# A change to a kernel

A Trainium2 kernel in raw Bass for eight cores. Each change is traced through the code before it is run; then its result is given, and at the end why.

## The inputs

From the reference program:

~~~python
kernel_name = 'mk_recurrent_d1_jaxref_1024_c9f6b4'
~~~

The reference program's inputs, by name, type and shape, before any split over the cores:

~~~text
L0_attn_x: float32 [8, 2048, 1024]
L0_attn_Wq: float32 [1024, 1024]
L0_attn_Wk: float32 [1024, 1024]
L0_attn_Wv: float32 [1024, 1024]
L0_attn_Wg: float32 [1024, 1024]
L0_attn_Wo_r: float32 [1024, 1024]
L0_attn_a_r: float32 [1024]
L0_attn_b_r: float32 [1024]
L0_attn_Wqkv: float32 [3072, 1024]
L0_attn_Wo_o: float32 [1024, 1024]
L0_attn_a_o: float32 [1024]
L0_attn_b_o: float32 [1024]
L0_ffn_w_gate: float32 [4096, 1024]
L0_ffn_w_up: float32 [4096, 1024]
L0_ffn_w_down: float32 [1024, 4096]
~~~

## The kernel

This version passes the check below. Parts that the changes do not touch are left out, as marked.

~~~python
import math
import contextlib
import numpy as np
import ml_dtypes
import concourse.bass as bass
import concourse.mybir as mybir
from concourse.bass_utils import run_bass_kernel_spmd
F32 = mybir.dt.float32
BF16 = mybir.dt.bfloat16
F16 = mybir.dt.float16
AX = mybir.AxisListType.X
ALU = mybir.AluOpType
ACT = mybir.ActivationFunctionType
N, D, NT, ND = 2048, 1024, 16, 8
HR, HO, HP, INNER = 8, 16, 8, 4096
# ... lines 16 to 31 left out
class Builder:
    def __init__(self):
# ... lines 34 to 38 left out
        self.x_d = dr("x", [N, D])
# ... lines 40 to 56 left out
        self.xn_h = ds("xn_h", [N, D])
        self.g_h = ds("g_h", [N, D])
        self.z_h = [ds("z_h0", [N, D]), ds("z_h1", [N, D])]
# ... lines 60 to 63 left out
    def build(self):
        nc = self.nc
        with contextlib.ExitStack() as es:
            E = es.enter_context
# ... lines 68 to 89 left out
            def _(sy):
                for src, dst in ((self.idn_d, self.midn), (self.idn16_d, self.id16)):
                    sy.dma_start(out=dst[:], in_=src).then_inc(self.cst, 16)
# ... lines 93 to 146 left out
class Prep:
    RING, LOADS = 40, 8
    def __init__(self, bld, es):
        nc = bld.nc
        self.bld = bld
        E = es.enter_context
        sb = lambda n, s, dt=F32: E(nc.sbuf_tensor("p_" + n, s, dt))
        sem = lambda n: E(nc.semaphore("p_" + n))
# ... lines 155 to 158 left out
        self.jk = [sb(f"jk{i}", [128, D], BF16) for i in range(2)]
# ... lines 160 to 170 left out
    def src(self, t):
# ... lines 172 to 176 left out
    def done(self, eng):
        for k in range(4):
            eng.wait_ge(self.st[k], 16 * (NTILE // 4))
    def sp(self, sy):
        for i in range(NTILE):
# ... lines 182 to 185 left out
            sy.dma_start(out=self.w[i % self.RING][:], in_=self.src(i)).then_inc(
# ... lines 187 to 210 left out
        ve.reduce_sum(out=self.tot[:, c:c + 1], in_=self.asum[:, b:b + cnt],
                      axis=AX).then_inc(self.tot_s)
        ve.wait_ge(self.pm_s, c + 1)
        self.dv.inc(ve.tensor_scalar(out=self.bld.wsc[:, c:c + 1], in0=self.pm[:, c:c + 1],
                                     scalar1=1.0 / (cnt * 128 * D), scalar2=1e-5,
                                     op0=ALU.mult, op1=ALU.max))
        ve.wait_ge(self.dv.h, self.dv.n)
        ve.tensor_scalar_mul(out=self.thr[:, c:c + 1], in0=self.bld.wsc[:, c:c + 1], scalar1=0.5)
        self.dv.inc(ve.tensor_scalar_mul(out=self.thr[:, 16 + c:17 + c],
                                         in0=self.bld.wsc[:, c:c + 1], scalar1=-0.5))
# ... lines 221 to 228 left out
        ve.tensor_scalar(out=self.lt[j % 3][:], in0=self.w[j % self.RING][:],
                         scalar1=self.thr[:, 16 + c:17 + c], scalar2=None,
                         op0=ALU.is_lt).then_inc(self.lt_s)
# ... lines 232 to 246 left out
    def act(self, se):
        i = 0
        for j in range(NTILE):
            while i < self.ahead[j]:
# ... lines 251 to 253 left out
                se.activation(out=self.jk[i % 2][:], in_=self.w[i % self.RING][:], func=ACT.Abs,
# ... lines 255 to 259 left out
            se.activation(out=self.stg[j % 4][:], in_=self.pt[j % 3][:],
                          func=ACT.Identity).then_inc(self.ev)
class Bit:
    def bit_init(self, bld, es, pre):
        nc = bld.nc
        self.bld, self.nc, self.pre = bld, nc, pre
        E = es.enter_context
        sb = lambda n, s, dt=F32: E(nc.sbuf_tensor(pre + n, s, dt))
        sem = lambda n: E(nc.semaphore(pre + n))
        self.sb, self.sem = sb, sem
        self.hs = sb("hs", [128, 2, NT])
        self.mx = sb("mx", [128, NT])
        self.mn = sb("mn", [128, NT])
        self.t2 = sb("t2", [128, 4])
        self.gm = sb("gm", [128, 8])
        self.gp = sb("gp", [128, 4])
        self.mm_ = sb("mm_", [128, NT])
        self.mt1 = sb("mt1", [128, NT])
        self.mc = sb("mc", [128, NT])
        self.rec = sb("rec", [128, NT])
        self.stA = sb("stA", [128, NT])
        self.stB = sb("stB", [128, NT])
        self.rq = sb("rq", [128, NT])
        self.so = sb("so", [128, NT])
        self.bst = [sb(f"bst{i}", [128, 2, 6]) for i in range(2)]
        self.mv = [sb(f"mv{i}", [128, 2]) for i in range(2)]
        self.iv = [sb(f"iv{i}", [128, 4]) for i in range(2)]
        self.half = bld.half
        self.qz, self.tq, self.tev = sem("qz"), sem("tq"), sem("tev")
        self.hst, self.gst, self.gv, self.gpw, self.ab = (
            sem("hst"), sem("gst"), sem("gv"), sem("gpw"), sem("ab"))
        self.mm, self.e2 = sem("mm"), sem("e2")
        self.mvs, self.ivs, self.us, self.th, self.sq = (
            sem("mvs"), sem("ivs"), sem("us"), sem("th"), sem("sq"))
        self.pl = Ch(es, nc, pre + "pl")
        self.dv = Ch(es, nc, pre + "dv")
    def dvw(self, ve, inst):
        self.dv.inc(inst)
        ve.wait_ge(self.dv.h, self.dv.n)
    def plw(self, ge, inst):
        self.pl.inc(inst)
        ge.wait_ge(self.pl.h, self.pl.n)
    def pe_stat(self, te, k):
        te.wait_ge(self.hst, k)
        te.matmul(self.pS[0][:, 0:2], self.bld.onem[:], self.t2[:, 0:2],
                  start=True, stop=True).then_inc(self.gst)
    def dve_stat(self, ve, k, cw, r_out):
        gm, mean = self.gm, self.gm[:, 0:1]
        ve.wait_ge(self.gst, k)
        self.dvw(ve, ve.tensor_copy(out=gm[:, 0:2], in_=self.pS[0][:, 0:2]))
        self.dvw(ve, ve.scalar_tensor_tensor(out=gm[:, 2:3], in0=mean, scalar=mean, in1=gm[:, 1:2],
                                             op0=ALU.mult, op1=ALU.subtract))
        ve.tensor_scalar(out=gm[:, 3:4], in0=gm[:, 2:3], scalar1=-1.0, scalar2=1e-5,
                         op0=ALU.mult, op1=ALU.add).then_inc(self.gv)
        ve.tensor_scalar_mul(out=gm[:, 4:5], in0=mean, scalar1=-1.0)
        self.dvw(ve, ve.tensor_scalar(out=self.mt1[:], in0=self.mn[:], scalar1=mean, scalar2=-1.0,
                                      op0=ALU.subtract, op1=ALU.mult))
        self.dvw(ve, ve.scalar_tensor_tensor(out=self.mm_[:], in0=self.mx[:], scalar=mean,
                                             in1=self.mt1[:], op0=ALU.subtract, op1=ALU.max))
        ve.wait_ge(self.gpw, k)
        self.dvw(ve, ve.tensor_scalar_max(out=self.mc[:], in0=self.mm_[:], scalar1=self.gp[:, 2:3]))
        self.dvw(ve, ve.reciprocal(out=self.rec[:], in_=self.mc[:]))
        self.dvw(ve, ve.tensor_scalar_mul(out=self.stA[:], in0=self.rec[:], scalar1=127.0))
        ve.tensor_scalar(out=self.stB[:], in0=self.stA[:], scalar1=gm[:, 4:5], scalar2=1536.0,
                         op0=ALU.mult, op1=ALU.add).then_inc(self.ab)
        self.dvw(ve, ve.tensor_scalar(out=r_out, in0=self.mc[:], scalar1=self.gp[:, 1:2],
                                      scalar2=cw, op0=ALU.mult, op1=ALU.mult))
    def pool_stat(self, ge, k):
        ge.wait_ge(self.gv, k)
        self.plw(ge, ge.tensor_tensor(out=self.gp[:, 0:1], in0=self.gm[:, 3:4],
                                      in1=self.half[:, 0:1], op=ALU.pow))
        ge.tensor_tensor(out=self.gp[:, 1:2], in0=self.gm[:, 3:4],
                         in1=self.half[:, 1:2], op=ALU.pow)
        ge.tensor_scalar(out=self.gp[:, 2:3], in0=self.gp[:, 0:1], scalar1=1e-5, scalar2=None,
                         op0=ALU.mult).then_inc(self.gpw)
    def pool_inv(self, ge, e):
        s = e % 2
        ge.wait_ge(self.mvs, e + 1)
        self.plw(ge, ge.tensor_tensor(out=self.iv[s][:, 0:1], in0=self.mv[s][:, 1:2],
                                      in1=self.half[:, 0:1], op=ALU.pow))
        self.plw(ge, ge.tensor_scalar(out=self.iv[s][:, 1:2], in0=self.iv[s][:, 0:1],
                                      scalar1=math.sqrt(1024.0 / 1023.0), scalar2=1e-6,
                                      op0=ALU.mult, op1=ALU.add))
# ... lines 343 to 348 stand in the diff
        nc, sb, sem = self.nc, self.sb, self.sem
        E = es.enter_context
        self.xqT = sb("xqT", [128, ND, N], BF16)
        self.vy = sb("vy", [128, NT, D], BF16)
        self.gs = sb("gs", [128, NT, D], BF16)
        self.wA = sb("wA", [128, 8, ND, 128], BF16)
        self.wB = sb("wB", [128, 8, ND, 128], BF16)
        self.wh = [sb(f"wh{i}", [128, 2, ND, 128], BF16) for i in range(2)]
# ... lines 357 to 363 stand in the diff
        self.jk = [sb(f"jk{i}", [128, D], BF16) for i in range(2)]
        self.aR = sb("aR", [128, D])
        self.bR = sb("bR", [128, D])
        self.cm = sb("cm", [128, 512], BF16)
        self.gpv = sb("gpv", [128, NT, HR])
        self.gpy = sb("gpy", [128, NT, HR])
        self.fv = sb("fv", [128, NT, HR])
        self.fy = sb("fy", [128, NT, HR])
        self.rg = sb("rg", [128, NT])
        self.cw = sb("cw", [128, 8])
        self.ve_ = [sb(f"ve{i}", [128, 2]) for i in range(2)]
        self.pS = [E(nc.psum_tensor(f"r_pS{i}", [128, 1024], F32)) for i in range(2)]
        self.pV = [E(nc.psum_tensor(f"r_pV{i}", [128, 512], F32)) for i in range(2)]
# ... lines 377 to 385 stand in the diff
        self.fac = sem("fac")
        self.vg, self.vd, self.gd = sem("vg"), sem("vd"), sem("gd")
        self.qk, self.qe, self.ke = sem("qk"), sem("qe"), sem("ke")
        self.sr, self.pa, self.pd, self.av, self.yd = (
            sem("sr"), sem("pa"), sem("pd"), sem("av"), sem("yd"))
        self.pr = sem("pr")
        self.on_act = [mt < 4 * ncc and mt % 2 == 0 for ncc, mt in self.UNITS]
        self.nU = len(self.UNITS)
        self.nA = sum(self.on_act)
        self.last = [i for i, (ncc, mt) in enumerate(self.UNITS) if mt == 4 * ncc + 3]
    def evicted(self, eng, u):
        h, i = divmod(u, self.nU)
        a = sum(self.on_act[:i + 1])
        if self.on_act[i]:
            eng.wait_ge(self.pa, h * self.nA + a)
# ... lines 401 to 411 stand in the diff
                         in_=self.bld.wT[BASE[w] + h]).then_inc(self.wh_s[h % 2], 16)
    def sp_w(self, sy, dst, name, sem):
        sy.dma_start(out=dst[:].rearrange("p i a c -> p i (a c)"),
# ... lines 415 to 421 stand in the diff
            sy.dma_start(out=dst[:], in_=src).then_inc(self.cst, 16)
        for dst, src in ((self.gpv, bld.gpv_d), (self.gpy, bld.gpy_d)):
            sy.dma_start(out=dst[:].rearrange("p t h -> p (t h)"), in_=src).then_inc(self.cst, 16)
        self.sp_w(sy, self.wA, "wv", self.wA_s)
        self.sp_w(sy, self.wB, "wg", self.wB_s)
        self.sp_wh(sy, 0)
# ... lines 428 to 465 stand in the diff
            te.wait_ge(self.tev, k - 1)
        pt = self.pV[i % 2][:].bitcast(F16)
        for j in range(8):
            ins = te.transpose(pt[:, j * 128:(j + 1) * 128],
                               self.yq[k % 3][:, j * 128:(j + 1) * 128], self.bld.id16[:])
        ins.then_inc(self.tq)
    def pe_vg(self, te, i):
        if i == 0:
            te.wait_ge(self.wA_s, 16)
            te.wait_ge(self.wB_s, 16)
        for o in range(4):
            w = (self.wA, self.wB)[o // 2]
            if i >= 1:
                if o < 2:
                    te.wait_ge(self.vd, 2 * i - 1 + o)
                else:
                    te.wait_ge(self.gd, 2 * i - 3 + o)
            for dt in range(ND):
                ins = te.matmul(self.half_(o), self.xqT[:, dt, i * 128:(i + 1) * 128],
                                w[:, 4 * (o % 2):4 * (o % 2) + 4, dt, :],
                                start=(dt == 0), stop=(dt == ND - 1))
            ins.then_inc(self.vg)
    def pe_qkp(self, te, h, g):
        c, j = divmod(g, 2)
        if g == 0:
            te.wait_ge(self.wh_s[h % 2], 32 * (h // 2 + 1))
        if 4 * h + c >= 1:
            te.wait_ge((self.qe, self.ke)[j], 4 * h + c)
        for dt in range(ND):
            ins = te.matmul(self.pJ[j][:], self.wh[h % 2][:, j, dt, :],
                            self.xqT[:, dt, c * 512:(c + 1) * 512],
                            start=(dt == 0), stop=(dt == ND - 1))
        ins.then_inc(self.qk)
    def pe_qk(self, te, u):
        h, i = divmod(u, self.nU)
        ncc, mt = self.UNITS[i]
        lo = max(mt - 4 * ncc, 0) * 128
        if i == 0:
            te.wait_ge(self.qe, 4 * h + 4)
            te.wait_ge(self.ke, 4 * h + 4)
        te.matmul(self.half_(u % 3)[:, lo:512], self.ks[h % 2][:, mt * 128:(mt + 1) * 128],
                  self.qs[h % 2][:, ncc * 512 + lo:(ncc + 1) * 512],
                  start=True, stop=True).then_inc(self.sr)
    def ybank(self, m):
        return self.half_(3) if m % 2 else self.pV[0][:]
    def pe_av(self, te, u):
        h, i = divmod(u, self.nU)
        ncc, mt = self.UNITS[i]
        m = 4 * h + 3 - ncc
        if mt == 0 and m >= 2:
            te.wait_ge(self.yd, m - 1)
        lo = max(mt - 4 * ncc, 0)
        for j in range(lo, 4):
            ins = te.matmul(self.ybank(m)[:, j * 128:(j + 1) * 128],
                            self.pp[u % 6][:, j * 128:(j + 1) * 128],
                            self.vy[:, mt, h * 128:(h + 1) * 128],
                            start=(mt == 0 and j == 0), stop=(mt == 4 * ncc + 3))
        ins.then_inc(self.av)
    def pe(self, te):
        self.pe_stat(te, 1)
        for i in range(NT):
            self.pe_t(te, i, i)
            if i >= 1:
                te.wait_ge(self.tev, i)
                self.pe_vg(te, i - 1)
        te.wait_ge(self.tev, NT)
        self.pe_vg(te, NT - 1)
        for g in range(8):
            self.pe_qkp(te, 0, g)
        te.wait_ge(self.vd, 2 * NT)
        te.wait_ge(self.gd, 2 * NT)
        self.pe_qk(te, 0)
        self.pe_qk(te, 1)
        for u in range(HR * self.nU):
            h, i = divmod(u, self.nU)
            self.evicted(te, u)
            if h + 1 < HR and i % 5 == 0 and i < 40:
                self.pe_qkp(te, h + 1, i // 5)
            if u + 2 < HR * self.nU:
                self.pe_qk(te, u + 2)
            self.pe_av(te, u)
        te.wait_ge(self.yd, 4 * HR)
        self.pe_stat(te, 2)
        self.pe_t(te, NT, 0)
        self.pe_t(te, NT + 1, 1)
        te.wait_ge(self.wA_s, 32)
        for i in range(NT):
            te.wait_ge(self.tev, NT + i + 1)
            if i >= 2:
                te.wait_ge(self.e2, i - 1)
            elif i == 0:
                te.wait_ge(self.gv, 2)
            for oc in range(2):
                for dt in range(ND):
                    ins = te.matmul(self.pS[i % 2][:, oc * 512:(oc + 1) * 512],
                                    self.yqT[i % 2][:, dt, :], self.wA[:, 4 * oc:4 * oc + 4, dt, :],
                                    start=(dt == 0), stop=(dt == ND - 1))
            ins.then_inc(self.mm)
            if i + 2 < NT:
                self.pe_t(te, NT + i + 2, i + 2)
    def act_q(self, se, k, src, i):
        if k >= 3:
            se.wait_ge(self.tq, k - 2)
        se.activation(out=self.yq[k % 3][:], in_=src, func=ACT.Identity,
                      scale=self.stA[:, i:i + 1], bias=self.stB[:, i:i + 1]).then_inc(self.qz)
    def act(self, se):
        for i in range(NT):
# ... lines 573 to 589 stand in the diff
                    se.activation(out=self.gs[:, i - 2, o * 512:(o + 1) * 512], in_=self.half_(2 + o),
                                  func=ACT.Silu, scale=self.rg[:, i - 2:i - 1]).then_inc(self.gd)
        for c in range(4):
            self.act_qe(se, 0, c)
        for u in range(HR * self.nU):
            h, i = divmod(u, self.nU)
            if self.on_act[i]:
                if u >= 6:
                    se.wait_ge(self.av, u - 5)
                se.wait_ge(self.sr, u + 1)
                se.activation(out=self.pp[u % 6][:], in_=self.half_(u % 3),
                              func=ACT.Identity).then_inc(self.pa)
            if h + 1 < HR and i % 10 == 2:
                self.act_qe(se, h + 1, i // 10)
        for i in range(NT):
            se.wait_ge(self.us, i + 1)
            if i >= 2:
                se.wait_ge(self.pr, i - 1)
            se.activation(out=self.tt_[i % 2][:], in_=self.u_buf(i), func=ACT.Tanh).then_inc(self.th)
            if i >= 1:
                self.act_sums(se, i - 1)
        self.act_sums(se, NT - 1)
        se.wait_ge(self.ab, 2)
        for i in range(NT):
            self.act_q(se, NT + i, self.vy[:, i, :], i)
    def act_sums(self, se, i):
        se.wait_ge(self.pr, i + 1)
        se.wait_ge(self.sq, NT + i)
        se.activation(out=self.jk[0][:], in_=self.vy[:, i, :], func=ACT.Identity,
                      accum_out=self.hs[:, 0, i:i + 1])
        se.activation(out=self.jk[1][:], in_=self.vy[:, i, :], func=ACT.Square,
                      accum_out=self.hs[:, 1, i:i + 1]).then_inc(self.sq)
    def act_qe(self, se, h, c):
        se.wait_ge(self.qk, 8 * h + 2 * c + 1)
        se.activation(out=self.qs[h % 2][:, c * 512:(c + 1) * 512], in_=self.pJ[0][:],
                      func=ACT.Identity).then_inc(self.qe)
    def pool(self, ge):
        for i in range(NT):
            s = i % 2
            ge.wait_ge(self.mvs, i + 1)
            self.plw(ge, ge.tensor_scalar(out=self.ve_[s][:, 0:1], in0=self.mv[s][:, 1:2],
                                          scalar1=1e-5, scalar2=None, op0=ALU.add))
            ge.tensor_tensor(out=self.ve_[s][:, 1:2], in0=self.ve_[s][:, 0:1],
                             in1=self.half[:, 1:2], op=ALU.pow).then_inc(self.rsd)
        self.pool_stat(ge, 1)
        for i in range(NT):
            self.pool_inv(ge, NT + i)
        self.pool_stat(ge, 2)
    def u_buf(self, i):
        return self.qs[i % 2][:].bitcast(F32)
    def dve_moments(self, ve, s, src):
        ve.bn_stats(out=self.bst[s][:, 0, :], in_=src[:, 0:512])
# ... lines 642 to 648 stand in the diff
                         op1=ALU.mult).then_inc(self.xn)
        ve.wait_ge(self.xn, i + 1)
        ve.tensor_reduce(out=self.mx[:, i:i + 1], in_=x[:], axis=AX, op=ALU.max)
        ve.tensor_reduce(out=self.mn[:, i:i + 1], in_=x[:], axis=AX, op=ALU.min).then_inc(self.xr)
    def dve_tev(self, ve, k, i, out):
        ve.wait_ge(self.tq, k + 1)
        ve.tensor_scalar_add(out=out, in0=self.pV[i % 2][:].bitcast(F16).rearrange(
            "p (a c) -> p a c", a=8), scalar1=-1536.0).then_inc(self.tev)
    def dve_vd(self, ve, i):
        for o in range(2):
            ve.wait_ge(self.vg, 4 * i + 1 + o)
            ve.tensor_tensor(
                out=self.vy[:, i, o * 512:(o + 1) * 512].rearrange("p (h c) -> p h c", h=4),
                in0=self.half_(o).rearrange("p (h c) -> p h c", h=4),
                in1=self.fv[:, i, 4 * o:4 * o + 4].unsqueeze(2).broadcast_to([128, 4, 128]),
                op=ALU.mult).then_inc(self.vd)
    def dve_ke(self, ve, h, c):
        ve.wait_ge(self.qk, 8 * h + 2 * c + 2)
        ve.tensor_copy(out=self.ks[h % 2][:, c * 512:(c + 1) * 512],
                       in_=self.pJ[1][:]).then_inc(self.ke)
    def dve_yd(self, ve, m):
        h, r = divmod(m, 4)
        ncc = 3 - r
        ve.wait_ge(self.av, self.nU * h + self.last[r] + 1)
        ve.tensor_tensor(
            out=self.vy[:, 4 * ncc:4 * ncc + 4, h * 128:(h + 1) * 128],
            in0=self.ybank(m).rearrange("p (t c) -> p t c", t=4),
            in1=self.fy[:, 4 * ncc:4 * ncc + 4, h:h + 1].broadcast_to([128, 4, 128]),
            op=ALU.mult).then_inc(self.yd)
    def dve_fac(self, ve):
        w = lambda n: self.bld.wsc[:, WCOL[n]:WCOL[n] + 1]
        ve.wait_ge(self.cst, 80)
        r = self.rq[:].unsqueeze(2).broadcast_to([128, NT, HR])
        self.dvw(ve, ve.tensor_scalar(out=self.rec[:], in0=self.rq[:], scalar1=w("wq"),
                                      scalar2=w("wk"), op0=ALU.mult, op1=ALU.mult))
        ve.tensor_tensor(out=self.fy[:], in0=self.gpy[:],
                         in1=self.rec[:].unsqueeze(2).broadcast_to([128, NT, HR]), op=ALU.mult)
        self.dvw(ve, ve.tensor_scalar_mul(out=self.mt1[:], in0=self.rq[:], scalar1=w("wv")))
        self.dvw(ve, ve.tensor_tensor(out=self.mt1[:], in0=self.mt1[:], in1=self.rq[:], op=ALU.mult))
        ve.tensor_tensor(out=self.fv[:], in0=self.gpv[:],
                         in1=self.mt1[:].unsqueeze(2).broadcast_to([128, NT, HR]), op=ALU.mult)
        self.dvw(ve, ve.scalar_tensor_tensor(out=self.rec[:], in0=self.mn[:], scalar=-1.0,
                                             in1=self.mx[:], op0=ALU.mult, op1=ALU.max))
        self.dvw(ve, ve.tensor_scalar_max(out=self.rec[:], in0=self.rec[:], scalar1=1e-5))
        ve.tensor_scalar_mul(out=self.bld.xfr[:], in0=self.rec[:], scalar1=1.0 / 127.0)
        self.dvw(ve, ve.reciprocal(out=self.mm_[:], in_=self.rec[:]))
        ve.tensor_scalar_mul(out=self.bld.xfa[:], in0=self.mm_[:], scalar1=127.0)
        ve.tensor_scalar_mul(out=self.rg[:], in0=self.rq[:], scalar1=w("wg")).then_inc(self.fac)
        ve.wait_ge(self.fac, 1)
    def dve(self, ve):
        wo = self.bld.wsc[:, WCOL["wor"]:WCOL["wor"] + 1]
        ve.memset(self.cw[:, 0:1], 1.0 / 127.0)
# ... lines 701 to 710 stand in the diff
        ve.wait_ge(self.sq, NT)
        ve.tensor_reduce(out=self.t2[:, 0:2], in_=self.hs[:], axis=AX, op=ALU.add).then_inc(self.hst)
        self.dve_stat(ve, 1, self.cw[:, 0:1], self.rq[:])
        self.dve_fac(ve)
        for i in range(NT + 1):
            if i < NT:
                self.dve_tev(ve, i, i, self.xqT[:, :, i * 128:(i + 1) * 128])
            if i >= 1:
                self.dve_vd(ve, i - 1)
        for c in range(4):
            self.dve_ke(ve, 0, c)
        for u in range(HR * self.nU):
            h, i = divmod(u, self.nU)
            ncc, mt = self.UNITS[i]
            if not self.on_act[i]:
                if u >= 6:
                    ve.wait_ge(self.av, u - 5)
                ve.wait_ge(self.sr, u + 1)
                lo = max(mt - 4 * ncc, 0) * 128
                src = self.half_(u % 3)[:, lo:512]
                dst = self.pp[u % 6][:, lo:512]
                if mt >= 4 * ncc:
                    ve.tensor_tensor(out=dst, in0=src, in1=self.cm[:, 0:512 - lo],
                                     op=ALU.mult).then_inc(self.pd)
                else:
                    ve.tensor_copy(out=dst, in_=src).then_inc(self.pd)
            if i in (18, 30, 38) or (i == 2 and h > 0):
                r = (18, 30, 38, 2).index(i)
                self.dve_yd(ve, 4 * h + r if r < 3 else 4 * h - 1)
            if h + 1 < HR and i % 10 == 7:
                self.dve_ke(ve, h + 1, i // 10)
        self.dve_yd(ve, 4 * HR - 1)
        for i in range(NT + 2):
            if i < NT:
                if i >= 2:
                    ve.wait_ge(self.ivs, i - 1)
                if i == 0:
                    ve.wait_ge(self.yd, 4 * HR)
                self.dve_moments(ve, i % 2, self.vy[:, i, :])
            if 1 <= i <= NT:
                self.dve_u(ve, i - 1)
            if i >= 2:
                j = i - 2
                y = self.vy[:, j, :]
                ve.wait_ge(self.th, j + 1)
                ve.tensor_tensor(out=y, in0=self.tt_[j % 2][:], in1=self.gs[:, j, :],
                                 op=ALU.mult).then_inc(self.pr)
                ve.wait_ge(self.pr, j + 1)
                ve.tensor_reduce(out=self.mx[:, j:j + 1], in_=y, axis=AX, op=ALU.max)
                self.dv.inc(ve.tensor_reduce(out=self.mn[:, j:j + 1], in_=y, axis=AX, op=ALU.min))
        ve.wait_ge(self.dv.h, self.dv.n)
        ve.wait_ge(self.sq, 2 * NT)
        ve.tensor_reduce(out=self.t2[:, 0:2], in_=self.hs[:], axis=AX, op=ALU.add).then_inc(self.hst)
        self.dve_stat(ve, 2, self.cw[:, 1:2], self.so[:])
        self.dve_tev(ve, NT, 0, self.yqT[0][:])
        for i in range(NT):
            if i + 1 < NT:
                if i >= 1:
                    ve.wait_ge(self.mm, i)
# ... lines 770 to 778 stand in the diff
        ve.wait_ge(self.ivs, i + 1)
        if i >= 2:
            ve.wait_ge(self.th, i - 1)
        self.dvw(ve, ve.scalar_tensor_tensor(out=self.u_buf(i), in0=self.vy[:, i, :],
                                             scalar=self.mv[s][:, 0:1], in1=self.aR[:],
                                             op0=ALU.subtract, op1=ALU.mult))
        ve.scalar_tensor_tensor(out=self.u_buf(i), in0=self.u_buf(i), scalar=self.iv[s][:, 2:3],
                                in1=self.bR[:], op0=ALU.mult, op1=ALU.add).then_inc(self.us)
class Ffn:
    H = NT // 2
    def __init__(self, bld, es):
        nc = bld.nc
        self.bld = bld
        E = es.enter_context
        sb = lambda n, s, dt=F32: E(nc.sbuf_tensor("f_" + n, s, dt))
        sem = lambda n: E(nc.semaphore("f_" + n))
        self.xqT = sb("xqT", [128, ND, N], BF16)
        self.gu = sb("gu", [128, self.H, INNER], BF16)
        self.w = [sb(f"w{i}", [128, 8, ND, 128], BF16) for i in range(4)]
        self.guT = [sb(f"guT{i}", [128, 32, 128], BF16) for i in range(2)]
        self.gt = [sb(f"gt{i}", [128, 512]) for i in range(3)]
        self.q16 = [sb(f"q16{i}", [128, D], F16) for i in range(3)]
        self.xs = [sb(f"xs{i}", [128, D]) for i in range(3)]
        self.rg = sb("rg", [128, NT])
        self.ru = sb("ru", [128, NT])
        self.gmx = sb("gmx", [128, self.H, 8])
        self.mc = sb("mc", [128, self.H])
        self.rec = sb("rec", [128, self.H])
        self.a2 = sb("a2", [128, self.H])
        self.r2 = sb("r2", [128, self.H])
        self.cw = sb("cw", [128, 4])
        self.pS = [E(nc.psum_tensor(f"f_pS{i}", [128, 1024], F32)) for i in range(3)]
        self.pT = [E(nc.psum_tensor(f"f_pT{i}", [128, 1024], F16)) for i in range(2)]
        self.xl = [sem(f"xl{i}") for i in range(3)]
        self.gst = [sem(f"gst{i}") for i in range(3)]
        self.wl = [sem(f"wl{i}") for i in range(4)]
        self.rs = sem("rs")
        self.qz, self.tp, self.te = sem("qz"), sem("tp"), sem("te")
        self.fm, self.fg, self.fu = sem("fm"), sem("fg"), sem("fu")
        self.s2 = sem("s2")
        self.dm, self.dg = sem("dm"), sem("dg")
        self.dv = Ch(es, nc, "f_dv")
    def dvw(self, ve, inst):
        self.dv.inc(inst)
        ve.wait_ge(self.dv.h, self.dv.n)
    def done(self, eng):
        for s in range(3):
            eng.wait_ge(self.gst[s], 16 * ((NT + 2 - s) // 3))
    def sp_w(self, sy, k):
        half, i = divmod(k, 12)
        dst = self.w[k % 4]
        if k >= 4:
            hp, ip = divmod(k - 4, 12)
            if ip < 8:
                sy.wait_ge(self.fm, 64 * hp + 8 * ip + 8)
            else:
                sy.wait_ge(self.dm, 8 * hp + 8)
        if i < 8:
            for j, name in enumerate(("wgate", "wup")):
                sy.dma_start(out=dst[:, 4 * j:4 * j + 4, :, :].rearrange("p i a c -> p i (a c)"),
                             in_=self.bld.tiles(name, 4 * i, 4 * i + 4)).then_inc(self.wl[k % 4], 16)
        else:
            b = BASE["wdown"]
            for j in range(2):
                src = self.bld.wT[b + 16 * j:b + 16 * j + 16].rearrange(
                    "(o q) p c -> q p o c", q=4)[i - 8]
                sy.dma_start(out=dst[:, 4 * j:4 * j + 4, :, :].rearrange("p i a c -> p i (a c)"),
                             in_=src).then_inc(self.wl[k % 4], 16)
    def sp(self, sy):
        for i in range(NT):
            if i >= 3:
                sy.wait_ge(self.qz, i - 2)
            sy.dma_start(out=self.xs[i % 3][:], in_=self.bld.xn_h[i * 128:(i + 1) * 128, :]).then_inc(
                self.xl[i % 3], 16)
# ... lines 853 to 855 left out
        for half in range(2):
# ... lines 857 to 860 left out
            for i in range(self.H):
# ... lines 862 to 867 left out
                sy.dma_start(out=self.bld.g_h[t * 128:(t + 1) * 128, :],
                             in_=self.xs[t % 3][:]).then_inc(self.gst[t % 3], 16)
    def pe_t(self, te, k):
        te.wait_ge(self.qz, k + 1)
# ... lines 872 to 877 left out
    def pe_gu(self, te, half, ic, i):
# ... lines 879 to 885 left out
        for j in range(2):
            for dt in range(ND):
                ins = te.matmul(self.pS[n % 3][:, j * 512:(j + 1) * 512],
# ... lines 889 to 892 left out
    def pe_d(self, te, half, i, it):
# ... lines 894 to 903 left out
        for oc in range(2):
            ins = te.matmul(self.pS[i % 3][:, oc * 512:(oc + 1) * 512], self.guT[t % 2][:, it, :],
# ... lines 906 to 927 left out
    def act_q(self, se, k, src, scale):
        if k >= 3:
            se.wait_ge(self.tp, k - 2)
        se.activation(out=self.q16[k % 3][:], in_=src, func=ACT.Identity, scale=scale,
                      bias=self.bld.c1536[:]).then_inc(self.qz)
    def act(self, se):
        se.wait_ge(self.rs, 1)
        for i in range(NT):
            se.wait_ge(self.xl[i % 3], 16 * (i // 3 + 1))
            self.act_q(se, i, self.xs[i % 3][:], self.bld.xfa[:, i:i + 1])
        for half in range(2):
            for n in range(64 * half, 64 * half + 64):
# ... lines 940 to 943 left out
                se.activation(out=self.gt[n % 3][:], in_=self.pS[n % 3][:, 0:512], func=ACT.Silu,
                              scale=self.rg[:, t:t + 1]).then_inc(self.fg)
            se.wait_ge(self.s2, half + 1)
            for i in range(self.H + 1):
                t = half * self.H + i
                if i < self.H:
                    for q in range(4):
                        self.act_q(se, NT + 4 * t + q, self.gu[:, i, q * D:(q + 1) * D],
                                   self.a2[:, i:i + 1])
                if i >= 1:
# ... lines 954 to 956 left out
                    se.activation(out=self.xs[(t - 1) % 3][:], in_=self.pS[(i - 1) % 3][:],
# ... lines 958 to 960 left out
        ve.tensor_scalar_add(out=out, in0=self.pT[k % 2][:].rearrange("p (a c) -> p a c", a=8),
                             scalar1=-1536.0).then_inc(self.te)
    def dve(self, ve):
        w = lambda n: self.bld.wsc[:, WCOL[n]:WCOL[n] + 1]
        ve.tensor_scalar_mul(out=self.rg[:], in0=self.bld.xfr[:], scalar1=w("wgate"))
        ve.tensor_scalar_mul(out=self.cw[:, 0:1], in0=w("wdown"), scalar1=1.0 / 127.0)
        ve.tensor_scalar_mul(out=self.ru[:], in0=self.bld.xfr[:], scalar1=w("wup")).then_inc(self.rs)
# ... lines 968 to 970 left out
        for half in range(2):
            for n in range(64 * half, 64 * half + 65):
                ic, i = divmod(n - 64 * half, self.H)
                t = half * self.H + i
                if ic < 8:
                    ve.wait_ge(self.fg, n + 1)
                    ve.scalar_tensor_tensor(out=self.gu[:, i, ic * 512:(ic + 1) * 512],
                                            in0=self.pS[n % 3][:, 512:1024],
# ... lines 979 to 1000 left out
class Ode(Bit):
    def __init__(self, bld, es):
        self.bit_init(bld, es, "o_")
        nc, sb, sem = self.nc, self.sb, self.sem
        E = es.enter_context
# ... lines 1006 to 1010 left out
        self.ks = [sb(f"ks{i}", [128, N], BF16) for i in range(2)]
# ... lines 1012 to 1021 left out
        self.jk = [self.pp[2], self.pp[3], self.kx[0]]
# ... lines 1023 to 1037 left out
        self.pS = [E(nc.psum_tensor(f"o_pS{i}", [128, 1024], F32)) for i in range(2)]
        self.pV = [E(nc.psum_tensor(f"o_pV{i}", [128, 512], F32)) for i in range(2)]
        self.pJ = [E(nc.psum_tensor(f"o_pJ{i}", [128, 512], F32)) for i in range(2)]
        self.s_rdy, self.p_rdy, self.av = sem("s_rdy"), sem("p_rdy"), sem("av")
# ... lines 1042 to 1057 left out
        self.xl = [sem("xl0"), sem("xl1")]
# ... lines 1059 to 1062 left out
        self.acc_d = nc.dram_tensor("acc_h", [N, D], F32, kind="Internal").ap()
# ... lines 1064 to 1076 left out
    def sp(self, sy):
        bld = self.bld
        sy.dma_start(out=self.idf[:], in_=bld.idnf_d).then_inc(self.cst, 16)
        sy.dma_start(out=self.hones[:], in_=bld.hones_d).then_inc(self.cst, 16)
        sy.dma_start(out=self.aO[:], in_=bld.prm_d[:, 2 * D:3 * D]).then_inc(self.cst, 16)
        sy.dma_start(out=self.bO[:], in_=bld.prm_d[:, 3 * D:4 * D]).then_inc(self.cst, 16)
        sy.dma_start(out=self.wo[:].rearrange("p i a c -> p i (a c)"),
                     in_=bld.tiles("woo", 0, 8)).then_inc(self.cst, 16)
# ... lines 1085 to 1087 left out
        for st in range(8):
            for hp in range(HP):
# ... lines 1090 to 1096 left out
                sy.dma_start(out=kx(64), in_=od(self.ks[b][0:64, :], 1)).then_inc(self.dup[b], 16)
                sy.dma_start(out=kx(0), in_=od(self.ks[b][64:128, :], 0)).then_inc(self.dup[b], 16)
# ... lines 1099 to 1113 left out
    def sp_acc(self, sy, st, hp):
# ... lines 1115 to 1121 left out
        for s in range(2):
            if hp < HP:
# ... lines 1124 to 1131 left out
                src = self.acc_d if st % 4 > 1 else self.bld.z_h[st // 4]
                sy.dma_start(out=self.zt[s][:], in_=self.zarg_d[rows, :]).then_inc(self.pzl[s], 16)
                sy.dma_start(out=self.ac[s][:], in_=src[rows, :]).then_inc(self.pzl[s], 16)
    def sp_b_load(self, sy, st, i):
        bld = self.bld
        rows = slice(i * 128, (i + 1) * 128)
        s = i % 2
        if st == -1:
            sy.dma_start(out=self.za[i % 4][:], in_=bld.z_h[0][rows, :]).then_inc(
                self.zal[i % 4], 16)
        elif st % 4 != 3:
            sy.dma_start(out=self.zt[s][:], in_=bld.z_h[st // 4][rows, :]).then_inc(self.zl[s], 16)
        else:
            sy.dma_start(out=self.ac[s][:], in_=self.acc_d[rows, :]).then_inc(self.acl[s], 16)
        if st == 7:
            sy.dma_start(out=self.zt[s][:], in_=bld.g_h[rows, :]).then_inc(self.zl[s], 16)
            sy.dma_start(out=self.x_ring(i), in_=bld.x_d[rows, :]).then_inc(self.xl[s], 16)
    def sp_b(self, sy, st):
        bld = self.bld
# ... lines 1151 to 1162 left out
        if st == 7:
            sy.wait_ge(self.av, 8 * 512)
        self.sp_b_load(sy, st, 0)
        self.sp_b_load(sy, st, 1)
        for i in range(NT):
            rows = slice(i * 128, (i + 1) * 128)
            dst = bld.out_d if st == 7 else bld.z_h[1] if st == 3 else self.zarg_d
# ... lines 1170 to 1183 left out
    def pe_t(self, te, k, i):
        te.wait_ge(self.qz, k + 1)
# ... lines 1186 to 1218 left out
    def pe_c(self, te, st):
# ... lines 1220 to 1225 left out
        for tt in range(NT):
            ins = te.matmul(self.pS[tt // 8][:, (tt % 8) * 128:(tt % 8 + 1) * 128], self.bld.one[:],
# ... lines 1228 to 1241 left out
    def pe_qk(self, te, st, n):
# ... lines 1243 to 1253 left out
        if h01 == 0:
            ins = te.matmul(self.pS[u % 2][:, 0:512], self.ks[b][lo, ev:ev + 128],
# ... lines 1256 to 1258 left out
            te.matmul(self.pS[u % 2][:, 512:1024], self.kx[b][hi, x:x + 128], self.qx[b][hi, q],
                      start=True, stop=True).then_inc(self.s_rdy)
        else:
            ins = te.matmul(self.pS[u % 2][:, 0:512], self.kx[b][lo, x:x + 128],
# ... lines 1263 to 1265 left out
            te.matmul(self.pS[u % 2][:, 512:1024], self.ks[b][hi, od:od + 128], self.qs[b][hi, q],
                      start=True, stop=True).then_inc(self.s_rdy)
    def pe_av(self, te, st, n):
# ... lines 1269 to 1285 left out
        ins.then_inc(self.av)
# ... lines 1287 to 1305 left out
    def pe_b(self, te, st):
# ... lines 1307 to 1310 left out
        for i in range(NT):
# ... lines 1312 to 1314 left out
            for oc in range(2):
                for dt in range(ND):
                    ins = te.matmul(self.pS[i % 2][:, oc * 512:(oc + 1) * 512],
# ... lines 1318 to 1330 left out
    def act_q(self, se, k, i):
        if k >= 3:
            se.wait_ge(self.tq, k - 2)
        se.activation(out=self.yq[k % 3][:], in_=self.hy[:, i, :], func=ACT.Identity,
                      scale=self.stA[:, i:i + 1], bias=self.stB[:, i:i + 1]).then_inc(self.qz)
    def act_c(self, se, st):
        se.wait_ge(self.ab, 2 * st + 1)
        for i in range(NT):
            self.act_q(se, st * 32 + i, i)
            if i == 3:
                for j in range(2):
                    se.wait_ge(self.rbm, 2 * st + j + 1)
                    se.activation(out=self.rbc[:, j * 1024:(j + 1) * 1024], in_=self.pS[j][:],
                                  func=ACT.Identity).then_inc(self.rb)
    def act_a(self, se, st):
        for n in range(512):
# ... lines 1347 to 1352 left out
            ins = se.activation(out=self.pp[u % 4][:], in_=self.pS[u % 2][:], func=ACT.Exp,
# ... lines 1354 to 1356 left out
    def act_b(self, se, st):
        k0 = st * 32 + 16
        e0 = (st + 1) * 16
        if st >= 0:
            se.wait_ge(self.ab, 2 * st + 2)
            for i in range(5):
                self.act_q(se, k0 + i, i)
        for i in range(NT + 4):
            if st >= 0 and i + 5 < NT:
                self.act_q(se, k0 + i + 5, i + 5)
            if st == 7:
                continue
            if i < NT:
                if st == -1:
# ... lines 1371 to 1373 left out
                    se.activation(out=self.jk[2][:], in_=self.za[i % 4][:], func=ACT.Identity,
# ... lines 1375 to 1379 left out
                se.activation(out=self.jk[1][:], in_=self.za[i % 4][:], func=ACT.Square,
# ... lines 1381 to 1386 left out
            if i >= 4:
# ... lines 1388 to 1391 left out
                se.activation(out=self.jk[0][:], in_=self.hy[:, j, :], func=ACT.Square,
# ... lines 1393 to 1402 left out
    def pool_b(self, ge, st):
        e0 = (st + 1) * 16
        if st == 7:
            for i in range(NT):
                ge.wait_ge(self.gg, i + 1)
                ge.wait_ge(self.xl[i % 2], 16 * (i // 2 + 1))
# ... lines 1409 to 1435 left out
        bld = self.bld
# ... lines 1437 to 1440 left out
        ve.tensor_scalar_mul(out=self.hon[:], in0=self.hones[:], scalar1=-0.125)
        wqkv, woo = (bld.wsc[:, WCOL[w]:WCOL[w] + 1] for w in ("wqkv", "woo"))
        ve.tensor_scalar_mul(out=self.cw[:, 0:1], in0=wqkv, scalar1=1.0 / 127.0)
        ve.tensor_scalar_mul(out=self.cw[:, 1:2], in0=woo, scalar1=0.25 / 127.0)
        ve.tensor_scalar_mul(out=self.cw[:, 3:4], in0=woo, scalar1=0.25 / 127.0 / 3.0)
        ve.memset(self.ex[:, 0:2], 0.5)
        ve.memset(self.ex[:, 2:4], -1.0)
        self.dvw(ve, ve.tensor_scalar_mul(out=self.cw[:, 2:3], in0=woo, scalar1=0.5 / 127.0))
        ve.tensor_copy(out=self.t2[:, 2:3], in_=self.cw[:, 0:1]).then_inc(self.dcst)
# ... lines 1450 to 1456 left out
        ve.tensor_scalar_add(out=out, in0=self.pV[i % 2][:].bitcast(F16).rearrange(
            "p (a c) -> p a c", a=8), scalar1=-1536.0).then_inc(self.tev)
    def dve_ctev(self, ve, st, i):
        self.dve_tev(ve, st * 32 + i, i, self.hqT[:, :, i * 128:(i + 1) * 128])
    def dve_pjf(self, ve, L, kind, c):
# ... lines 1462 to 1474 left out
        else:
            dst = self.qs[b] if kind == "q" else self.ks[b]
# ... lines 1477 to 1479 left out
    def dve_bound(self, ve, L):
        b = L % 2
        ve.wait_ge(self.pjf, 13 * L + 12 if L % HP == 0 else 13 * L + 8)
        ve.tensor_reduce(out=self.mqk[:, 0:1], in_=self.qs[b][:], axis=AX, op=ALU.max,
                         apply_absolute_value=True)
        self.dvw(ve, ve.tensor_reduce(out=self.mqk[:, 1:2], in_=self.ks[b][:], axis=AX, op=ALU.max,
                                      apply_absolute_value=True))
        self.dvw(ve, ve.tensor_mul(out=self.mqk[:, 2:3], in0=self.mqk[:, 0:1],
                                   in1=self.mqk[:, 1:2]))
        ve.tensor_scalar_mul(out=self.lb[:], in0=self.bld.one[:],
                             scalar1=self.mqk[:, 2:3]).then_inc(self.lb_s)
# ... lines 1491 to 1493 left out
        ve.tensor_copy(out=self.negc[L % 2][:], in_=self.pJ[gg % 2][:, 0:2]).then_inc(self.pjf)
# ... lines 1495 to 1497 left out
        ve.tensor_reduce(out=self.t2[:, 0:2], in_=self.hs[:], axis=AX,
                         op=ALU.add).then_inc(self.hst)
        self.dve_stat(ve, 2 * st + 1, self.cw[:, 0:1], self.rq[:])
        ve.tensor_tensor(out=self.uu[:].rearrange("p (t c) -> p t c", c=128),
                         in0=self.idf[:].unsqueeze(1).broadcast_to([128, NT, 128]),
                         in1=self.rq[:].unsqueeze(2).broadcast_to([128, NT, 128]),
                         op=ALU.mult).then_inc(self.rd)
# ... lines 1505 to 1517 left out
    def dve_yn(self, ve, st, m):
# ... lines 1519 to 1523 left out
        ve.wait_ge(self.av, 8 * m + 8)
        self.dvw(ve, ve.reciprocal(out=rd[:].unsqueeze(2), in_=pt[:, :, 64:65]))
        ve.tensor_tensor(out=self.hy[:, 4 * ncc:4 * ncc + 4, h * 64:(h + 1) * 64],
                         in0=pt[:, :, 0:64], in1=rd[:].unsqueeze(2).broadcast_to([128, 4, 64]),
                         op=ALU.mult).then_inc(self.yn_s)
# ... lines 1529 to 1553 left out
    def dve_b(self, ve, st):
# ... lines 1555 to 1557 left out
        if st >= 0:
# ... lines 1559 to 1571 left out
            self.dve_stat(ve, 2 * st + 2, self.cw[:, c:c + 1], self.so[:])
            for i in range(3):
                self.dve_btev(ve, k0, i)
        for i in range(NT + 5):
# ... lines 1576 to 1581 left out
            if i % 2 == 0 and 2 <= i <= NT:
                self.dve_moments(ve, st, i // 2 - 1)
# ... lines 1584 to 1595 left out
    def dve_e2(self, ve, st, i):
# ... lines 1597 to 1608 left out
        ve.scalar_tensor_tensor(out=za[:], in0=self.pS[s][:], scalar=self.so[:, i:i + 1],
# ... lines 1610 to 1615 left out
    def dve_moments(self, ve, st, p):
        e0 = (st + 1) * 16
        c = slice(2 * p, 2 * p + 2)
        ve.wait_ge(self.zsq, e0 + 2 * p + 2)
        self.dvw(ve, ve.tensor_scalar_mul(out=self.mu[:, c], in0=self.s1[:, c], scalar1=1.0 / D))
        self.dvw(ve, ve.tensor_mul(out=self.mt1[:, c], in0=self.mu[:, c], in1=self.s1[:, c]))
        self.dvw(ve, ve.scalar_tensor_tensor(out=self.mm_[:, c], in0=self.mt1[:, c], scalar=-1.0,
                                             in1=self.s2[:, c], op0=ALU.mult, op1=ALU.add))
        ve.tensor_scalar(out=self.var[:, c], in0=self.mm_[:, c], scalar1=1.0 / (D - 1),
                         scalar2=0.0, op0=ALU.mult, op1=ALU.max).then_inc(self.mvs)
# ... lines 1626 to 1630 left out
        self.dvw(ve, ve.scalar_tensor_tensor(out=self.u_buf(i), in0=z[:], scalar=self.mu[:, i:i + 1],
                                             in1=self.aO[:], op0=ALU.subtract, op1=ALU.mult))
        ve.wait_ge(self.ivs, e // 2 + 1)
        ve.scalar_tensor_tensor(out=self.u_buf(i), in0=self.u_buf(i), scalar=self.inv[:, i:i + 1],
                                in1=self.bO[:], op0=ALU.mult, op1=ALU.add).then_inc(self.us)
def _host_consts():
    g64 = 1.0 - np.exp(np.linspace(math.log(1 / 32), math.log(1 / 512), HR))
    gpv = np.empty((128, 128), np.float64)
    gpy = np.empty((128, 128), np.float64)
    for mt in range(NT):
        for h in range(HR):
# ... lines 1642 to 1686 left out
~~~

## The check

Each version is built for the chip and then run in the instruction-level simulator with its race detector on. The run must end, and the outputs must be finite and agree with the reference within bounds. A version can fail by a data race, a semaphore race, a deadlock, NaN or inf, wrong values, a read of memory that it has not written, or a refusal by the build. The simulator fills memory that was never written with NaN and refuses most reads of bytes that still belong to an earlier tile. The race detector takes semaphore waits and drains, with what follows from them, as order. Queue order serves between TensorE's matmuls and transposes, except in the row-tile case below; on another engine it does not order a compute instruction's write after an earlier compute instruction's read, whatever the distance. It also counts as data races, when nothing orders them, two engines on one PSUM bank and 32-partition quadrant, reads included; two matmuls from different row tiles of one tiling mode into one bank and quadrant; and two Pool instructions in which different Q7 cores both read or both write the same 16 partitions, the cores being counted from each operand's start partition. A wait on an engine's compute instruction covers its earlier compute instructions. Most reads of SBUF or PSUM bytes last written under another tensor's name are refused, padding included.

## Change 1, to the kernel above

~~~diff
--- before.py
+++ after.py
@@ -343,6 +343,7 @@
         ge.tensor_tensor(out=self.iv[s][:, 2:3], in0=self.iv[s][:, 1:2],
                          in1=self.half[:, 2:3], op=ALU.pow).then_inc(self.ivs)
 class Ret(Bit):
+    XS = 5
     UNITS = [(ncc, mt) for ncc in (3, 2, 1, 0) for mt in range(4 * ncc + 4)]
     def __init__(self, bld, es):
         self.bit_init(bld, es, "r_")
@@ -357,7 +358,8 @@
         self.qs = [sb(f"qs{i}", [128, N], BF16) for i in range(2)]
         self.ks = [sb(f"ks{i}", [128, N], BF16) for i in range(2)]
         self.pp = [sb(f"pp{i}", [128, 512], BF16) for i in range(6)]
-        self.xs = [sb(f"xs{i}", [128, D]) for i in range(3)]
+        self.xs = ([sb(f"xs{i}", [128, D]) for i in range(3)]
+                   + [k[:].bitcast(F32) for k in self.ks])
         self.yq = [sb(f"yq{i}", [128, D], F16) for i in range(3)]
         self.yqT = [sb(f"yqT{i}", [128, ND, 128], BF16) for i in range(2)]
         self.tt_ = [sb(f"tt{i}", [128, D], BF16) for i in range(2)]
@@ -377,9 +379,9 @@
         self.pJ = [E(nc.psum_tensor(f"r_pJ{i}", [128, 512], F32)) for i in range(2)]
         self.half_ = lambda k: self.pS[k // 2][:, (k % 2) * 512:(k % 2 + 1) * 512]
         self.cst = sem("cst")
-        self.xl = [sem(f"xl{i}") for i in range(3)]
-        self.xst = [sem(f"xst{i}") for i in range(3)]
-        self.zst = [sem(f"zst{i}") for i in range(3)]
+        self.xl = [sem(f"xl{i}") for i in range(self.XS)]
+        self.xst = [sem(f"xst{i}") for i in range(self.XS)]
+        self.zst = [sem(f"zst{i}") for i in range(self.XS)]
         self.wA_s, self.wB_s = sem("wA"), sem("wB")
         self.wh_s = [sem("wh0"), sem("wh1")]
         self.rsd, self.xn, self.xr = sem("rsd"), sem("xn"), sem("xr")
@@ -401,11 +403,11 @@
         else:
             eng.wait_ge(self.pd, h * (self.nU - self.nA) + i + 1 - a)
     def done(self, eng):
-        for s in range(3):
-            eng.wait_ge(self.zst[s], 16 * ((NT + 2 - s) // 3))
+        for s in range(self.XS):
+            eng.wait_ge(self.zst[s], 16 * ((NT + self.XS - 1 - s) // self.XS))
     def sp_x(self, sy, src, i, k):
-        sy.dma_start(out=self.xs[k % 3][:], in_=src[i * 128:(i + 1) * 128, :]).then_inc(
-            self.xl[k % 3], 16)
+        sy.dma_start(out=self.xs[k % self.XS][:], in_=src[i * 128:(i + 1) * 128, :]).then_inc(
+            self.xl[k % self.XS], 16)
     def sp_wh(self, sy, h):
         for j, w in enumerate(("wq", "wk")):
             sy.dma_start(out=self.wh[h % 2][:, j, :, :].rearrange("p a c -> p (a c)"),
@@ -415,7 +417,7 @@
                      in_=self.bld.tiles(name, 0, 8)).then_inc(sem, 16)
     def sp(self, sy):
         bld = self.bld
-        for k in range(3):
+        for k in range(self.XS):
             self.sp_x(sy, bld.x_d, k, k)
         for dst, src in ((self.aR, bld.prm_d[:, 0:D]), (self.bR, bld.prm_d[:, D:2 * D]),
                          (self.cm, bld.cmask_d)):
@@ -428,38 +430,44 @@
         self.sp_wh(sy, 1)
         for i in range(NT):
             sy.wait_ge(self.xn, i + 1)
-            sy.dma_start(out=bld.xn_h[i * 128:(i + 1) * 128, :], in_=self.xs[i % 3][:]).then_inc(
-                self.xst[i % 3], 16)
-            if i >= 1 and i + 2 < NT:
-                k = i - 1
-                sy.wait_ge(self.xst[k % 3], 16 * (k // 3 + 1))
+            sy.dma_start(out=bld.xn_h[i * 128:(i + 1) * 128, :], in_=self.xs[i % self.XS][:]).then_inc(
+                self.xst[i % self.XS], 16)
+            k = i - 2
+            if k >= 0 and k + self.XS < NT:
+                sy.wait_ge(self.xst[k % self.XS], 16 * (k // self.XS + 1))
                 sy.wait_ge(self.sq, k + 1)
                 sy.wait_ge(self.xr, k + 1)
-                self.sp_x(sy, bld.x_d, k + 3, k + 3)
-        for s in range(3):
-            sy.wait_ge(self.xst[s], 16 * ((NT + 2 - s) // 3))
+                self.sp_x(sy, bld.x_d, k + self.XS, k + self.XS)
+        for s in range(self.XS):
+            sy.wait_ge(self.xst[s], 16 * ((NT + self.XS - 1 - s) // self.XS))
         sy.wait_ge(self.sq, NT)
         sy.wait_ge(self.xr, NT)
         for i in range(NT):
-            if i >= 3:
-                sy.wait_ge(self.qz, i - 2)
+            if i >= self.XS:
+                sy.wait_ge(self.qz, i - self.XS + 1)
             self.sp_x(sy, bld.xn_h, i, NT + i)
         sy.wait_ge(self.vg, 4 * NT)
         self.sp_w(sy, self.wA, "wor", self.wA_s)
         sy.wait_ge(self.qz, NT)
-        for i in range(3):
+        early = [i for i in range(self.XS) if (2 * NT + i) % self.XS < 3]
+        for i in early:
             self.sp_x(sy, bld.xn_h, i, 2 * NT + i)
         for h in range(2, HR):
             sy.wait_ge(self.qk, 8 * (h - 1))
             self.sp_wh(sy, h)
+        sy.wait_ge(self.av, HR * self.nU)
+        for i in range(self.XS):
+            if i not in early:
+                self.sp_x(sy, bld.xn_h, i, 2 * NT + i)
         for i in range(NT):
             k = 2 * NT + i
             sy.wait_ge(self.e2, i + 1)
-            sy.dma_start(out=bld.z_h[0][i * 128:(i + 1) * 128, :], in_=self.xs[k % 3][:]).then_inc(
-                self.zst[i % 3], 16)
-            if i + 3 < NT:
-                sy.wait_ge(self.zst[i % 3], 16 * (i // 3 + 1))
-                self.sp_x(sy, bld.xn_h, i + 3, k + 3)
+            sy.dma_start(out=bld.z_h[0][i * 128:(i + 1) * 128, :], in_=self.xs[k % self.XS][:]).then_inc(
+                self.zst[i % self.XS], 16)
+            j = i - 2
+            if j >= 0 and j + self.XS < NT:
+                sy.wait_ge(self.zst[j % self.XS], 16 * (j // self.XS + 1))
+                self.sp_x(sy, bld.xn_h, j + self.XS, 2 * NT + j + self.XS)
     def pe_t(self, te, k, i):
         te.wait_ge(self.qz, k + 1)
         if i >= 2:
@@ -573,17 +581,17 @@
             se.wait_ge(self.xn, i + 1)
             if i >= 1:
                 se.wait_ge(self.sq, i)
-            se.activation(out=self.jk[0][:], in_=self.xs[i % 3][:], func=ACT.Identity,
+            se.activation(out=self.jk[0][:], in_=self.xs[i % self.XS][:], func=ACT.Identity,
                           accum_out=self.hs[:, 0, i:i + 1])
-            se.activation(out=self.jk[1][:], in_=self.xs[i % 3][:], func=ACT.Square,
+            se.activation(out=self.jk[1][:], in_=self.xs[i % self.XS][:], func=ACT.Square,
                           accum_out=self.hs[:, 1, i:i + 1]).then_inc(self.sq)
         se.wait_ge(self.ab, 1)
         se.wait_ge(self.fac, 1)
         for i in range(NT + 2):
             if i < NT:
                 k = NT + i
-                se.wait_ge(self.xl[k % 3], 16 * (k // 3 + 1))
-                self.act_q(se, i, self.xs[k % 3][:], i)
+                se.wait_ge(self.xl[k % self.XS], 16 * (k // self.XS + 1))
+                self.act_q(se, i, self.xs[k % self.XS][:], i)
             if i >= 2:
                 for o in range(2):
                     se.wait_ge(self.vg, 4 * (i - 2) + 3 + o)
@@ -642,7 +650,7 @@
         self.dvw(ve, ve.bn_stats(out=self.bst[s][:, 1, :], in_=src[:, 512:1024]))
         ve.bn_aggr(out=self.mv[s][:], in_=self.bst[s][:].rearrange("p a b -> p (a b)")).then_inc(self.mvs)
     def dve_norm(self, ve, i):
-        x = self.xs[i % 3]
+        x = self.xs[i % self.XS]
         ve.wait_ge(self.rsd, i + 1)
         ve.tensor_scalar(out=x[:], in0=x[:], scalar1=self.mv[i % 2][:, 0:1],
                          scalar2=self.ve_[i % 2][:, 1:2], op0=ALU.subtract,
@@ -701,10 +709,10 @@
         self.dvw(ve, ve.tensor_scalar_mul(out=self.cw[:, 1:2], in0=wo, scalar1=1.0 / 127.0))
         for i in range(NT + 1):
             if i < NT:
-                ve.wait_ge(self.xl[i % 3], 16 * (i // 3 + 1))
+                ve.wait_ge(self.xl[i % self.XS], 16 * (i // self.XS + 1))
                 if i >= 2:
                     ve.wait_ge(self.rsd, i - 1)
-                self.dve_moments(ve, i % 2, self.xs[i % 3])
+                self.dve_moments(ve, i % 2, self.xs[i % self.XS])
             if i >= 1:
                 self.dve_norm(ve, i - 1)
         ve.wait_ge(self.xr, NT)
@@ -770,9 +778,9 @@
                 self.dve_tev(ve, NT + i + 1, i + 1, self.yqT[(i + 1) % 2][:])
             k = 2 * NT + i
             ve.wait_ge(self.mm, i + 1)
-            ve.wait_ge(self.xl[k % 3], 16 * (k // 3 + 1))
-            ve.scalar_tensor_tensor(out=self.xs[k % 3][:], in0=self.pS[i % 2][:],
-                                    scalar=self.so[:, i:i + 1], in1=self.xs[k % 3][:],
+            ve.wait_ge(self.xl[k % self.XS], 16 * (k // self.XS + 1))
+            ve.scalar_tensor_tensor(out=self.xs[k % self.XS][:], in0=self.pS[i % 2][:],
+                                    scalar=self.so[:, i:i + 1], in1=self.xs[k % self.XS][:],
                                     op0=ALU.mult, op1=ALU.add).then_inc(self.e2)
     def dve_u(self, ve, i):
         s = i % 2
~~~

### Trace

1. The hunks, in order.
- `XS = 5` is a class constant on `Ret`.
- `self.xs` becomes three `[128, D]` F32 tensors plus `k[:].bitcast(F32)` for both `ks`.
- `xl`, `xst` and `zst` go from three to five semaphores each.
- `done` and `sp_x` use modulus 5.
- `sp`: five first loads, refills two iterations behind, phase-two waits on `qz, i - self.XS + 1`, a split third phase (`early`, then a wait on `av`), and z stores with delayed refills.
- `act`, `dve_norm`, `dve` and the e2 block: indices go from modulus 3 to modulus 5.

2. Is the alias legal in shape and definition order? `self.ks` is built two lines before `self.xs`. Each `ks` is `[128, N]` BF16, 2048 * 2 = 4096 bytes per partition. As F32 that is 1024 elements, which equals D. Slots 3 and 4 are therefore full-size slots, and no SBUF is added. The entries for slots 3 and 4 are access patterns, and the uses are `[:]`, `[:, 0:512]`, `[:, 512:1024]` and DMA operands. `pV[i % 2][:].bitcast(F16)` is already sliced in `pe_t`, and `u_buf` already hands a bitcast `qs` to DVE and ACT. The DMA has F32 on both sides, so there is no cast, and a cast is what would need the GpSimd queue. The bytes keep the name `ks`, so a later read as `ks` or through the bitcast does not cross a tensor name. Six semaphores are added; the printed parts of `Ret` and `Bit` make about 53, against 256 per core in the Trainium skill. The total over all phases cannot be formed.

3. First phase refills. Loads k = 0..4 go out at once. At i = 2, k = 0: the waits are `xst[0]` >= 16, `sq` >= 1 and `xr` >= 1, then load 5 goes into slot 0. At i = 7, k = 5: `xst[0]` >= 32, then load 10. At i = 12, k = 10: `xst[0]` >= 48, then load 15. At i = 13, k = 11 gives 16, not below NT, so nothing is loaded. Loads 5..15 each go out once.
Readers of a slot are the store (`xst`), ACT Identity and Square (`sq` on the Square covers the Identity) and DVE (`xr` on the min covers moments, norm and max). All three are waited for.

4. Can a semaphore have two DMAs in flight, where partial counts could mix? Load k+5 follows `xn` and `xr` of k, which follow the DVE wait on `xl` for k. Store i+5 on `xst[i % 5]` comes at iteration i+5, while the wait for store i stands at iteration i+2 for i <= 10; stores 11..15 have no successor in their slot. Final counts (20 - s)//5 are 4, 3, 3, 3, 3, and slot 0 holds 0, 5, 10, 15. They agree.

5. Second phase. Load k = 16 + i: i = 0 slot 1, i = 2 slot 3, i = 3 slot 4, i = 4 slot 0. Before any of them SP waits all `xst`, `sq` >= 16 and `xr` >= 16, so slots are free and `xn_h` is fully landed. At i = 5 the wait is `qz` >= 1, i.e. act_q 0, which read k = 16, slot 1; load 21 is slot 1. At i = 15: `qz` >= 11, act_q 10, k = 26, slot 1; load 31 is slot 1. ACT waits `xl[1]` >= 16 * 4 for k = 16; slot 1 has had 1, 6, 11, 16, four loads. Right.

6. Does `dve_ke` write `ks` while ACT or a DMA still uses slots 3 or 4? In phase two these slots hold i = 2, 3, 7, 8, 12, 13. The first `dve_ke(ve, 0, c)` stands after `dve_tev` for i = 15, which waits `tq` >= 16. The transposes behind it wait `te.wait_ge(self.qz, k + 1)`, so `qz` >= 16, and ACT had waited `xl` for each load. DMA, ACT, PE and DVE are chained by semaphores.
DVE's own phase-one reads of these bytes come earlier on the same chain through `xr`. Closed.
The four `ke` writes fill columns 0..2047, and `pe_qk` waits `ke` >= 4h + 4, so no F32 residue reaches the matmul.

7. Third phase, early loads. (32 + i) % 5 for i = 0..4 is 2, 3, 4, 0, 1, so `early` is [0, 3, 4] on slots 2, 0, 1: the separate tensors. `qz` >= 16 precedes, so act_q has read them all. No `ks` byte is touched here.

8. Late loads. i = 1 is k = 33, slot 3 (`ks[0]`); i = 2 is k = 34, slot 4 (`ks[1]`). They wait `sy.wait_ge(self.av, HR * self.nU)`. nU = 16 + 12 + 8 + 4 = 40, so the value is 320, and `pe_av` increments once per u over 320 trips. Could a `pe_qk` still be reading? The loop issues `pe_qk(u + 2)` before `pe_av(u)`, so the last `pe_av` is behind every `pe_qk`. The Trainium skill says matmuls complete in program order, and a wait on a matmul's increment covers the earlier matmuls. DVE's `ke` writes precede, since PE waited `ke`. No later printed access names `ks`; `u_buf` uses `qs`. Closed.

9. Is there a deadlock in that wait? To reach `av` = 320, PE needs `wh` for h = 2..7, whose loads are issued above the wait, and the `wor` load is also above it. `av` depends on no phase-three load. DVE e2 at i = 0 needs k = 32, an early load. None of PE, ACT or DVE up to `av` waits on `e2` or a later `xl`. SP passes.

10. Third-phase counts. k = 32: slot 2 loads 2, 7, 12, 17, 22, 27, 32, seven; the wait is 16 * (32//5 + 1) = 112. k = 33: slot 3 has 3, 8, ..., 33, seven, 112. k = 35: slot 0 has 0..35, eight, 128. Issue order 32, 35, 36, 33, 34 does not reorder any one slot. Refills: i = 2, j = 0, `zst[0]` >= 16, load 5 as k = 37, slot 2, which is the slot of k = 32. A middle trip, i = 8, j = 6: `zst[1]` >= 32, load k = 43, slot 3, that of k = 38. Last, i = 12, j = 10: `zst[0]` >= 48, load 15. DVE at i = 5 needs load 5, which needs only e2 >= 3 and the store of row block 0, so it moves on.
Although `zst` is indexed by i % 5 and the slot by (32 + i) % 5, each pairs the same i with i + 5. `done` expects 4, 3, 3, 3, 3 and matches.

11. The printed `xs` references left on modulus 3 belong to `Ffn`, which has its own `xs`. The handover from `Prep` to `Ret`, where slots 3 and 4 are now written at once, is left out; the five loads enter at the same point of `sp` as the three did.

12. Weighing: no fault found. The riskiest new access is the load of k = 33 and 34 over `ks` after attention, closed by `sy.wait_ge(self.av, HR * self.nU)`. What remains is the unseen handover and the builder's treatment of a bitcast DMA destination. A pass is forecast.

Verdict before the run: it passes the check (chance of passing: 88 in 100).

### Result

The version passed the check. It also gave the right result on a Trainium2 chip.

## Why change 1 passed

A near version was refused by the build:

~~~text
AssertionError: ran out of SBUF while allocating tensor r_bR (dt.float32[128, 1024]); need 4096B, have 1024B (base=228320, top=229344)
  line 1686, in kernel: nc = bld.build()
  line 82, in build: ret = Ret(self, own)
  line 367, in __init__: self.bR = sb("bR", [128, D])
  line 267, in <lambda>: sb = lambda n, s, dt=F32: E(nc.sbuf_tensor(pre + n, s, dt))
~~~

From that version to this one:

~~~diff
--- before.py
+++ after.py
@@ -344,5 +344,5 @@
                          in1=self.half[:, 2:3], op=ALU.pow).then_inc(self.ivs)
 class Ret(Bit):
-    XS = 6
+    XS = 5
     UNITS = [(ncc, mt) for ncc in (3, 2, 1, 0) for mt in range(4 * ncc + 4)]
     def __init__(self, bld, es):
@@ -359,5 +359,6 @@
         self.ks = [sb(f"ks{i}", [128, N], BF16) for i in range(2)]
         self.pp = [sb(f"pp{i}", [128, 512], BF16) for i in range(6)]
-        self.xs = [sb(f"xs{i}", [128, D]) for i in range(self.XS)]
+        self.xs = ([sb(f"xs{i}", [128, D]) for i in range(3)]
+                   + [k[:].bitcast(F32) for k in self.ks])
         self.yq = [sb(f"yq{i}", [128, D], F16) for i in range(3)]
         self.yqT = [sb(f"yqT{i}", [128, ND, 128], BF16) for i in range(2)]
@@ -449,9 +450,14 @@
         self.sp_w(sy, self.wA, "wor", self.wA_s)
         sy.wait_ge(self.qz, NT)
-        for i in range(self.XS):
+        early = [i for i in range(self.XS) if (2 * NT + i) % self.XS < 3]
+        for i in early:
             self.sp_x(sy, bld.xn_h, i, 2 * NT + i)
         for h in range(2, HR):
             sy.wait_ge(self.qk, 8 * (h - 1))
             self.sp_wh(sy, h)
+        sy.wait_ge(self.av, HR * self.nU)
+        for i in range(self.XS):
+            if i not in early:
+                self.sp_x(sy, bld.xn_h, i, 2 * NT + i)
         for i in range(NT):
             k = 2 * NT + i
~~~

The riskiest point is that slots 3 and 4 of `self.xs` are the bytes of `ks[0]` and `ks[1]`, through `k[:].bitcast(F32)`. Each is 2048 * 2 = 4096 bytes, so D F32 elements fit exactly and no SBUF is added to the kernel before the change.

The sharing is safe at both ends. Before attention, `dve_ke` first writes `ks` after `dve_tev` for i = 15, behind `te.wait_ge(self.qz, k + 1)`, so ACT has read all x blocks. After attention, blocks 1 and 2 (k = 33, 34) load only behind `sy.wait_ge(self.av, HR * self.nU)`, which is 320; the last `pe_qk`, the reader of `ks`, is issued before the last `pe_av`. The early loads use only slots 2, 0 and 1.

The near version had `XS = 6` and six separate tensors, 24576 bytes against 12288 here. It stopped at `r_bR`: "need 4096B, have 1024B". The alias together with `XS = 5` frees 12288 bytes, while `bR` and the buffers printed after it need roughly 7.2 KiB. Five separate tensors (not run) would free only 4096, which makes 5120 with the 1024 left: by the printed sizes `bR` and `cm` would use that up, leaving nothing for `gpv`. The deciding rule, that allocations must fit under the printed top, comes from the message; the order over shared bytes comes from the code.

The trace in hindsight. The forecast was right. Step 2's byte count, which adds no SBUF, is what separates this version from the near one. Steps 6 and 8 carried the order: the two ends of the time in which `ks` belongs to attention, closed by the `qz`/`tq` chain and by the `av` wait at 320. Step 9 rightly showed that this wait cannot block, since the weights it depends on are loaded above it and nothing up to `av` = 320 waits on a phase-three x load.

The recounted slots, load counts and wait values agree with the code.

Step 2 rested on a guess that a bitcast keeps the name `ks`; the pass does not test it, since by the printed code each use writes these bytes anew under its own form before reading them. Step 11 left the handover from `Prep` open and step 12 the bitcast DMA destination; the pass settles these two for this simulator run. The chip's right result is separate evidence, and it bears on the values only.

To carry over. When extra ring slots are aliased onto a buffer that is idle in some phases, check the byte size, then find the wait that puts the owner's first write after the ring's last read and the one that puts the ring's next load after the owner's last read, and check that this wait depends on no load placed below it.
